# A change to a kernel

A Trainium2 kernel in raw Bass. Each change is traced through the code before it is run; then its result is given, and at the end why.

## The inputs

From the reference program:

~~~python
kernel_name = 'mk_decoder_postln_d1_seqx_r8_f45a67'
~~~

The reference program's inputs, by name, type and shape:

~~~text
x: float32 [64, 64, 128]
ctx_1024: float32 [64, 64, 128]
L0_attn_w_qc: float32 [128, 32]
L0_attn_w_qup: float32 [32, 512]
L0_attn_w_k: float32 [128, 64]
L0_attn_w_v: float32 [128, 64]
L0_attn_g_qnorm: float32 [64]
L0_attn_g_knorm: float32 [64]
L0_attn_w_gate: float32 [64, 3]
L0_attn_b_gate: float32 [3]
L0_attn_sink_logit: float32 [8]
L0_attn_w_out_group: float32 [2, 256, 64]
L0_attn_w_out: float32 [128, 128]
L0_xattn_Wq: float32 [128, 128]
L0_xattn_bq: float32 [128]
L0_xattn_Wk: float32 [128, 128]
L0_xattn_bk: float32 [128]
L0_xattn_Wv: float32 [128, 128]
L0_xattn_bv: float32 [128]
L0_xattn_Wo: float32 [128, 128]
L0_xattn_bo: float32 [128]
L0_ffn_norm_scale: float32 [128]
L0_ffn_gate_w: float32 [128, 8]
L0_ffn_gate_b: float32 [8]
L0_ffn_mlp1_w: float32 [8, 128, 512]
L0_ffn_mlp1_b: float32 [8, 512]
L0_ffn_mlp2_w: float32 [8, 256, 128]
L0_ffn_mlp2_b: float32 [8, 128]
~~~

## The kernel

This version passes the check below. Parts that the changes do not touch are left out, as marked.

~~~python
import math
import numpy as np
import concourse.bass as bass
from concourse import mybir
from concourse.alu_op_type import AluOpType as ALU
from contextlib import ExitStack
F32 = mybir.dt.float32
BF16 = mybir.dt.bfloat16
F32R = mybir.dt.float32r
U32 = mybir.dt.uint32
I32 = mybir.dt.int32
HIGH = 0xFFFFF000
ACT = mybir.ActivationFunctionType
AX = mybir.AxisListType
P = 128
T = 64
NEG = -1.0e30
CAP = 4096
TRASH = 2 * CAP
ROW = P + 2
SPLIT = 20
PARTS = ((0, SPLIT), (SPLIT, CAP // P - SPLIT))
PART_PAIRS = tuple(n + 4 for t, n in PARTS)
PAIRS = sum(PART_PAIRS)
LISTS = (0, 8 * P * SPLIT + P)
DISP = 8 * CAP + 2 * P
SIGMA7 = 1.0 / (1.0 + math.exp(-1.702 * 7.0))
class Count:
    def __init__(self, eng, sem):
        self.eng, self.sem, self.n, self.shift = eng, sem, 0, None
    def add(self, ins):
        self.n += 1
        ins.then_inc(self.sem, 1)
        return self.n
    def upto(self, n):
        self.eng.wait_ge(self.sem, n if self.shift is None else self.shift + n)
    def settle(self):
        self.upto(self.n)
class Tile:
    def __init__(self, at, lag):
        i, u, unroll, tiles = at
        self.i, self.c, self.unroll = i, u - lag, unroll
        self.static = isinstance(i, int)
        self.t = i * unroll + self.c
        self.live = not self.static or 0 <= self.t < tiles
        self.u2, self.u4 = self.c % 2, self.c % 4
    def wait(self, eng, sem, per=1):
        eng.wait_ge(sem, (self.t + 1) * per)
    def free(self, eng, sem, ahead, per=1):
        if not self.static or self.t >= ahead:
            eng.wait_ge(sem, (self.t + 1 - ahead) * per)
    def ring(self, sems, back=0):
        return sems[(self.c - back) % len(sems)]
    def wait_ring(self, eng, sems, per, back=0):
        if not self.static or self.t >= back:
            n = len(sems)
            eng.wait_ge(self.ring(sems, back), (self.i * (self.unroll // n) + (self.c - back) // n + 1) * per)
def unrolled(slot, tiles, lags, unroll):
    for s in range(tiles + lags):
        slot((s // unroll, s % unroll, unroll, tiles))
TABLES = {"table": 2 * 64 + 2 * 64 + 1 + 3 + 3 + 8 + 32 + 32 + 4 * 69 + P, "table64": 512 + 2 * P, "table32": P + 512}
def columns(ap, *widths):
    ends = [sum(widths[:i + 1]) for i in range(len(widths))]
    return [ap[:, e - w:e] for e, w in zip(ends, widths)]
def attention(nc, x, xT, table, table64, table32, v_dram, x1, tiles, later, disp):
    H, D, W = 8, 64, 69
    GW = 4 * W
    LAG, U = 9, 4
    with ExitStack() as ctx:
        def sb(name, shape, dt=F32):
            return ctx.enter_context(nc.sbuf_tensor("a_" + name, shape, dt))
        def sem(name):
            return ctx.enter_context(nc.semaphore("a_" + name))
# ... lines 74 to 81 left out
        wc = sb("wc", [P, 4, P])
        gg = sb("gg", [P, 2, D])
        wg = sb("wg", [P, 3])
        maskb = sb("maskb", [P, GW], BF16)
        idb = sb("idb", [P, P], BF16)
        halfneg = sb("halfneg", [P, 16])
        xTt = sb("xTt", [P, 2, P])
        xt = sb("xt", [P, 2, P])
        qk = sb("qk", [P, 4, 10, D])
        sq = sb("sq", [P, 2, 9, D])
        ta = sb("ta", [P, 9, 32])
        tb = sb("tb", [P, 9, 32])
        ss = sb("ss", [P, 9])
        ms = sb("ms", [P, 2, 10])
        rinv = sb("rinv", [P, 4, 10])
        kd = sb("kd", [P, 2, 2, D])
        VB = sb("VB", [P, 4, 2, P])
        qT = sb("qT", [P, 2, 4, P])
        KB = sb("KB", [P, 2, 2, W])
        mx = sb("mx", [P, H])
        s5 = sb("s5", [P, 2, H, 5])
        gl = sb("gl", [P, H, 3])
        nbg = sb("nbg", [P, 3])
        nb = sb("nb", [P, 2, H])
        u3 = sb("u3", [P, H, 3])
        mc = sb("mc", [P, H])
        arg = sb("arg", [P, 2, H, 7])
        ex = sb("ex", [P, 2, H, 7])
        den = sb("den", [P, 2, H, 3])
# ... lines 111 to 117 left out
        E = sb("E", [P, 4, H, D])
        Pm = sb("Pm", [P, 2, H, D])
        PT = sb("PT", [P, 4, P])
        mT = sb("mT", [P, 4, P])
        r = sb("r", [P, 2, P])
        st = sb("st", [P, 6])
        mv = sb("mv", [P, 2, 2])
        ve = sb("ve", [P, 1])
        rs = sb("rs", [P, 2])
        xo = sb("xo", [P, 2, P])
        ps = ctx.enter_context(nc.psum_tensor("a_ps", [P, 8, 512], F32))
        flat = ps[:, 0:2, :].rearrange("p a b -> p (a b)")
        ps_qk = flat[:, 0:9 * D].rearrange("p (h d) -> p h d", d=D)
        ps_qkv = flat[:, 0:10 * D].rearrange("p (h d) -> p h d", d=D)
        ps_y = ps[:, 1, 256:256 + P]
        ps_qT, ps_kT = ps[:, 2, :], ps[:, 3, 0:P]
        ps_S = ps[:, 4:6, 0:GW]
        ps_Sh = ps_S.rearrange("p a (h w) -> p a h w", w=W)
        ps_PT, ps_mT = ps[:, 6, :], ps[:, 7, :]
        loaded, factors_in = sem("loaded"), sem("factors_in")
        made = sem("made")
        prods, weights_kept = sem("prods"), sem("weights_kept")
        xT_in, x_in, stored = ([sem(f"{k}{i}") for i in range(2)] for k in ("xT_in", "x_in", "stored"))
        v_spread, v_kept = ([sem(f"{k}{i}") for i in range(4)] for k in ("v_spread", "v_kept"))
        sined, scores_kept, gate_args = sem("sined"), sem("scores_kept"), sem("gate_args")
        projected, kqv_copied, squared = sem("projected"), sem("kqv_copied"), sem("squared")
        roped, mean_sq, inv_rms, k_normed = sem("roped"), sem("mean_sq"), sem("inv_rms"), sem("k_normed")
        turned, qT_copied, kT_copied, k_means = sem("turned"), sem("qT_copied"), sem("kT_copied"), sem("k_means")
        scored, maxed, exped, args, small_exp = sem("scored"), sem("maxed"), sem("exped"), sem("args"), sem("small_exp")
        mixing, mixed, P_turned, PT_copied = sem("mixing"), sem("mixed"), sem("P_turned"), sem("PT_copied")
        summed, mT_copied, y_done, y_added = sem("summed"), sem("mT_copied"), sem("y_done"), sem("y_added")
        ln_var, ln_rstd, x1_done = sem("ln_var"), sem("ln_rstd"), sem("x1_done")
        dve_n, pool_n = sem("dve_n"), sem("pool_n")
        NLOAD = 2
        def rstd(t):
            if t + 7 < tiles:
                return rinv[:, (t + 7) % 4, 9:10], inv_rms, t + 8
            return rs[:, t % 2:t % 2 + 1], ln_rstd, t + 8 - tiles
        block = ctx.enter_context(nc.Block())
        @block.sync
        def _(sp):
# ... lines 159 to 163 left out
            def slot(at):
                a = Tile(at, 0)
                n = a.t - 7 - later.FILLS
                if a.live and 0 <= n < len(later.loads):
                    dst, src = later.loads[n]
                    sp.dma_start(dst, src).then_inc(later.loaded, 16)
                if a.live and 6 <= a.t < 6 + later.FILLS:
                    c = a.t - 6
                    if c == 0:
                        sp.wait_ge(later.pattern_made, 2)
                    sp.dma_start(disp[c * later.CHUNK:(c + 1) * later.CHUNK, :].rearrange("(p j) d -> p (j d)", p=P),
                                 later.pattern).then_inc(later.filled, 16)
                if a.live and a.t == 6 + later.FILLS:
                    sp.dma_start(disp[8 * CAP:, :].rearrange("(p j) d -> p (j d)", p=P), later.pattern[:, 0:2 * ROW]).then_inc(later.filled, 16)
                if a.live:
                    a.free(sp, projected, 2)
                    sp.dma_start(xTt[:, a.u2, :], xT[:, bass.ds(a.t * P, P)]).then_inc(a.ring(xT_in), 16)
                b = Tile(at, 1)
                if b.live:
                    b.wait(sp, kqv_copied)
                    sp.dma_start(v_dram[bass.ds(b.t * P, P), :], qk[:, b.u4, 9, :]).then_inc(b.ring(v_kept), 16)
                e = Tile(at, 5)
                if e.live:
                    e.wait_ring(sp, v_kept, 16)
                    e.free(sp, summed, 4)
                    for q in range(2):
                        for h in range(2):
                            sp.dma_start(VB[D * h:D * h + D, e.u4, q, D * h:D * h + D],
                                         v_dram[bass.ds(e.t * P + D * q, D), :]).then_inc(e.ring(v_spread), 16)
                f = Tile(at, 7)
                if f.live:
                    f.free(sp, y_added, 2)
                    sp.dma_start(xt[:, f.u2, :], x[bass.ds(f.t * P, P), :]).then_inc(f.ring(x_in), 16)
                g = Tile(at, 10)
                if g.live:
                    g.wait(sp, x1_done)
                    sp.dma_start(x1[bass.ds(g.t * P, P), :], xo[:, g.u2, :]).then_inc(g.ring(stored), 16)
# ... lines 201 to 204 left out
        def _(pe):
# ... lines 206 to 209 left out
            def output_product():
                for c in range(4):
                    g, f = c // 2, (c % 2) * P
                    last = nc.tensor.matmul(ps_mT[:, c * P:(c + 1) * P], wogT[:, g, f:f + P], wout[:, g, :],
                                            start=True, stop=True)
                last.then_inc(prods, 1)
            def slot(at):
# ... lines 217 to 225 left out
                if e.live:
# ... lines 227 to 234 left out
                    for c in range(4):
                        for g in range(2):
                            for q in range(2):
                                last = nc.tensor.matmul(
# ... lines 239 to 241 left out
                                    start=False, stop=True, skip_group_check=True)
                    last.then_inc(scored, 1)
                if d.live:
                    d.wait(pe, roped)
                    d.wait(pe, k_normed)
                    d.free(pe, qT_copied, 1)
# ... lines 248 to 251 left out
                    nc.tensor.transpose(ps_kT, kd[:, d.u2, :, :].rearrange("p h d -> p (h d)"),
                                        idf[:, :]).then_inc(turned, 1)
                if k.live:
                    k.wait(pe, mT_copied)
                    k.free(pe, y_added, 1)
                    before = Tile(at, 1)
                    if before.live:
                        before.wait(pe, squared)
                    for c in range(4):
                        last = nc.tensor.matmul(ps_y, mT[:, c, :], wc[:, c, :], start=(c == 0), stop=(c == 3))
# ... lines 262 to 285 left out
        def _(act):
            act.wait_ge(prods, 1)
            nc.scalar.activation(wqkv[:, 0:512], ps_qT, ACT.Copy).then_inc(weights_kept, 1)
            def slot(at):
                a, d, e, h = (Tile(at, n) for n in (0, 3, 4, 7))
                if h.live:
                    h.wait(act, P_turned)
                    h.free(act, summed, 1)
                    nc.scalar.activation(PT[:, :, :].rearrange("p c t -> p (c t)"), ps_PT,
                                         ACT.Copy).then_inc(PT_copied, 1)
                if d.live:
                    d.wait(act, turned)
                    d.free(act, scored, 2)
                    nc.scalar.activation(qT[:, d.u2, :, :].rearrange("p c t -> p (c t)"), ps_qT,
                                         ACT.Copy).then_inc(qT_copied, 1)
                    nc.scalar.activation(KB[:, d.u2, :, 0:D], ps_kT.rearrange("p (b k) -> p b k", b=2),
                                         ACT.Copy).then_inc(kT_copied, 1)
                if e.live:
                    e.wait(act, maxed)
                    e.free(act, mixed, 4)
                    e.free(act, mixing, 2)
                    for g in range(H):
                        last = nc.scalar.activation(E[:, e.u4, g, :], ps_Sh[:, g % 2, g // 2, 0:D], ACT.Exp,
                                                    bias=nb[:, e.u2, g:g + 1], scale=rinv[:, e.u4, g:g + 1],
                                                    accum_out=den[:, e.u2, g, 1:2])
                    last.then_inc(exped, 1)
                    e.wait(act, args)
                    e.wait(act, gate_args)
                    nc.scalar.activation(ex[:, e.u2, :, :], arg[:, e.u2, :, :], ACT.Exp).then_inc(small_exp, 1)
                if a.live:
                    a.wait(act, projected)
                    a.free(act, turned, 4)
                    a.wait_ring(act, v_kept, 16, back=4)
                    nc.scalar.activation(qk[:, a.u4, :, :], ps_qkv, ACT.Copy).then_inc(kqv_copied, 1)
                    a.free(act, mean_sq, 2)
                    nc.scalar.activation(sq[:, a.u2, :, :], ps_qk, ACT.Square).then_inc(squared, 1)
                    if a.t == 0:
                        act.wait_ge(prods, 2)
                        nc.scalar.activation(wc[:, :, :].rearrange("p c n -> p (c n)"), ps_mT,
                                             ACT.Copy).then_inc(weights_kept, 1)
                if h.live:
                    h.wait(act, summed)
                    h.free(act, y_done, 1)
                    nc.scalar.activation(mT[:, :, :].rearrange("p c t -> p (c t)"), ps_mT,
                                         ACT.Copy).then_inc(mT_copied, 1)
            unrolled(slot, tiles, LAG, U)
        @block.gpsimd
        def _(pool):
            n = Count(pool, pool_n)
            G = nc.gpsimd
            n.add(G.memset(halfneg[:, :], -0.5))
            G.memset(later.blank, 0.0).then_inc(later.pattern_made, 1)
            pool.wait_ge(later.pattern_made, 1)
# ... lines 339 to 341 left out
            G.memset(later.ones[:, :], 1.0).then_inc(later.cleared, 1)
            G.memset(later.halfneg[:, :], -0.5).then_inc(later.cleared, 1)
            G.memset(later.onesb[:, :], 1.0).then_inc(later.cleared, 1)
            G.memset(later.Bs[:, :], 0.0).then_inc(later.cleared, 1)
# ... lines 346 to 352 left out
            def slot(at):
                b, e, f, k = (Tile(at, n) for n in (1, 4, 6, 8))
                if f.live:
                    f.wait(pool, mixing)
                    f.free(pool, P_turned, 2)
                    c = n.add(G.tensor_tensor(
                        Pm[:, f.u2, :, :], E[:, f.u4, :, :],
                        pa[:, f.u2, :].unsqueeze(2).to_broadcast([P, H, D]), ALU.mult))
                    n.upto(c)
                    Pv = Pm[:, f.u2, :, :].rearrange("p h (n k) -> p (h n) k", n=2)
                    G.tensor_tensor(
                        Pv, Pv, pc[:, f.u2, :, :].rearrange("p h n -> p (h n)").unsqueeze(2)
                        .to_broadcast([P, 2 * H, 32]), ALU.add).then_inc(mixed, 1)
                if b.live:
                    b.wait(pool, kqv_copied)
                    b.free(pool, roped, 1)
                    q = qk[:, b.u4, 0:9, :]
                    G.tensor_tensor(tb[:, :, :].rearrange("p h (w k) -> p h w k", w=2),
                                    q[:, :, 0:32].rearrange("p h (w k) -> p h w k", w=2)[:, :, ::-1, :],
                                    sin[:, :].rearrange("p (w k) -> p w k", w=2).unsqueeze(1).to_broadcast([P, 9, 2, 16]),
                                    ALU.mult).then_inc(sined, 1)
                if e.live:
                    e.wait(pool, scores_kept)
                    e.free(pool, small_exp, 2)
                    c = n.add(G.tensor_tensor(gl[:, :, :], s5[:, e.u2, :, 2:5],
                                              rinv[:, e.u4, 0:H].unsqueeze(2).to_broadcast([P, H, 3]), ALU.mult))
                    n.upto(c)
                    G.tensor_tensor(arg[:, e.u2, :, 4:7], nbg[:, :].unsqueeze(1).to_broadcast([P, H, 3]),
                                    gl[:, :, :], ALU.subtract).then_inc(gate_args, 1)
                if k.live:
                    k.wait(pool, ln_var)
                if k.live and not b.live:
                    G.tensor_tensor(rs[:, k.u2:k.u2 + 1], ve[:, :], halfneg[:, 0:1], ALU.pow).then_inc(ln_rstd, 1)
                if b.live:
                    b.wait(pool, mean_sq)
                    b.free(pool, exped, 4)
                    b.free(pool, x1_done, 11)
                    w = 10 if k.live else 9
                    G.tensor_tensor(rinv[:, b.u4, 0:w], ms[:, b.u2, 0:w], halfneg[:, 0:w],
                                    ALU.pow).then_inc(inv_rms, 1)
            unrolled(slot, tiles, LAG, U)
        @block.vector
        def _(dve):
            n = Count(dve, dve_n)
            V = nc.vector
            n.add(V.memset(VB[:, :, :, :], 0.0))
            dve.wait_ge(loaded, 16 * NLOAD)
            n.add(V.tensor_copy(idb[:, :], idf[:, :]))
            n.add(V.tensor_copy(maskb[:, :], maskf[:, :]))
            n.add(V.tensor_copy(u3[:, :, 2], snk[:, :]))
            for h in range(2):
                n.add(V.scalar_tensor_tensor(gg[:, h, :], gq[:, :], D ** -0.5, gk[:, :], ALU.mult, ALU.mult))
            n.add(V.tensor_scalar(wg[:, :], wgate[:, :], gqc[:, 0:1], None, ALU.mult))
            n.settle()
            n.add(V.tensor_copy(KB[:, :, :, 66:69].rearrange("p b q w -> p (b q) w"),
                                wg[:, :].unsqueeze(1).to_broadcast([P, 4, 3])))
            n.settle()
            dve.sem_inc(made, 1)
            def slot(at):
                b, c, d, e, f, k, l = (Tile(at, m) for m in (1, 2, 3, 4, 5, 8, 9))
                if e.live:
                    e.wait(dve, scored)
                    n_max = n.add(V.tensor_reduce(mx[:, :].rearrange("p (h a) -> p a h", a=2),
                                                  ps_Sh[:, :, :, 0:D], AX.X, ALU.max))
                    e.free(dve, gate_args, 2)
                    V.tensor_copy(s5[:, e.u2, :, :].rearrange("p (h a) w -> p a h w", a=2),
                                  ps_Sh[:, :, :, D:W]).then_inc(scores_kept, 1)
                    n.upto(n_max)
                    e.wait(dve, inv_rms)
                    e.free(dve, exped, 2)
                    V.scalar_tensor_tensor(nb[:, e.u2, :], mx[:, :], -1.0, rinv[:, e.u4, 0:H], ALU.mult,
                                           ALU.mult).then_inc(maxed, 1)
                if k.live:
                    k.wait(dve, y_done)
                    k.wait_ring(dve, x_in, 16)
                    k.free(dve, x1_done, 2)
                    V.tensor_tensor(r[:, k.u2, :], ps_y, xt[:, k.u2, :], ALU.add).then_inc(y_added, 1)
                if b.live:
                    b.wait(dve, squared)
                    n_ss = n.add(V.tensor_reduce(ss[:, :], sq[:, b.u2, :, :], AX.X, ALU.add))
                if k.live:
                    k.wait(dve, y_added)
                    n_bn = n.add(V.bn_stats(st[:, :], r[:, k.u2, :]))
                if b.live:
                    n.upto(n_ss)
                    b.free(dve, inv_rms, 2)
                    V.tensor_scalar(ms[:, b.u2, 0:9], ss[:, :], 1.0 / D, 1e-6, ALU.mult, ALU.add).then_inc(mean_sq, 1)
                if k.live:
                    n.upto(n_bn)
                    n_mv = n.add(V.bn_aggr(mv[:, k.u2, :], st[:, :]))
                if d.live:
                    d.wait(dve, kT_copied)
                    V.tensor_reduce(KB[:, d.u2, :, 64:66],
                                    KB[:, d.u2, :, 0:D].rearrange("p b (n k) -> p b n k", n=2),
                                    AX.X, ALU.add).then_inc(k_means, 1)
                if k.live:
                    n.upto(n_mv)
                    if b.live and b.t >= 2:
                        dve.wait_ge(inv_rms, b.t - 1)
                    if not b.live:
                        dve.wait_ge(ln_rstd, max(k.t + 7 - tiles, 0))
                    V.tensor_scalar(ms[:, b.u2, 9:10] if b.live else ve[:, :], mv[:, k.u2, 1:2], 1e-5, None,
                                    ALU.add).then_inc(ln_var, 1)
                if l.live:
                    inv_std, done, count = rstd(l.t)
                    dve.wait_ge(done, count)
                    l.wait_ring(dve, stored, 16, back=2)
                    V.tensor_scalar(xo[:, l.u2, :], r[:, l.u2, :], mv[:, l.u2, 0:1], inv_std,
                                    ALU.subtract, ALU.mult).then_inc(x1_done, 1)
                if e.live:
                    e.wait(dve, scores_kept)
                    n_un = n.add(V.scalar_tensor_tensor(
                        u3[:, :, 0:2], s5[:, e.u2, :, 0:2], 1.0 / 32,
                        rinv[:, e.u4, 0:H].unsqueeze(2).to_broadcast([P, H, 2]), ALU.mult, ALU.mult))
                if b.live:
                    b.wait(dve, kqv_copied)
                    q = qk[:, b.u4, 0:9, :]
                    n_ta = n.add(V.tensor_tensor(ta[:, :, :], q[:, :, 0:32],
                                                 cos[:, :].unsqueeze(1).to_broadcast([P, 9, 32]), ALU.mult))
                if e.live:
                    n.upto(n_un)
                    n_mc = n.add(V.tensor_reduce(mc[:, :], u3[:, :, :], AX.X, ALU.max))
                    e.wait(dve, maxed)
                    e.free(dve, small_exp, 2)
                    n.add(V.tensor_tensor(arg[:, e.u2, :, 3], snk[:, :], nb[:, e.u2, :], ALU.add))
                if c.live:
                    c.wait(dve, inv_rms)
                    c.wait(dve, roped)
                    c.free(dve, turned, 2)
                    V.scalar_tensor_tensor(kd[:, c.u2, :, :], qk[:, c.u4, 8:9, :].to_broadcast([P, 2, D]),
                                           rinv[:, c.u4, 8:9], gg[:, :, :], ALU.mult,
                                           ALU.mult).then_inc(k_normed, 1)
                if e.live:
# ... lines 486 to 488 left out
                if b.live:
                    n.upto(n_ta)
                    b.wait(dve, sined)
                    V.tensor_tensor(q[:, :, 0:32], ta[:, :, :], tb[:, :, :], ALU.add).then_inc(roped, 1)
                if e.live:
                    n.upto(n_arg)
# ... lines 495 to 518 left out
class Later:
    FILL = 16
    FILLS = 8 * CAP // (P * FILL)
    CHUNK = P * FILL
    WIDTH = 5 * P + 8 + 4 + 6 * 8 + 3 + P + 4 + 8 * 2 * P
    def __init__(self, nc, ctx, ap):
        E, I = 8, 256
        def sb(name, shape, dt=F32):
            return ctx.enter_context(nc.sbuf_tensor("l_" + name, shape, dt))
        def sem(name):
            return ctx.enter_context(nc.semaphore("l_" + name))
# ... lines 530 to 553 left out
        self.halfneg = sb("halfneg", [P, 4])
# ... lines 555 to 566 left out
def cross_attention(nc, ctx, ps, x1, ctxT, biases, disp, block_table, tiles, later):
    H, D, T = 16, 8, 64
    LAG, U = 28, 4
    BATCHES = ((0, 8), (8, 8), (16, 4), (20, 4), (24, 4), (28, 4))
# ... lines 571 to 581 left out
    def sb(name, shape, dt=F32):
        return ctx.enter_context(nc.sbuf_tensor("x_" + name, shape, dt))
    def sem(name):
        return ctx.enter_context(nc.semaphore("x_" + name))
# ... lines 586 to 595 left out
    R = later.R
# ... lines 597 to 608 left out
    M = sb("M", [P, 2, 8, 8])
# ... lines 610 to 613 left out
    nb = sb("nb", [P, 8])
# ... lines 615 to 628 left out
    KB = later.keys.rearrange("p (b q c k) -> p b q c k", b=3, q=2, c=8)
    mx = sb("mx", [P, H])
    sh = later.shifted[:, 0:2 * H * T].rearrange("p (b h k) -> p b h k", b=2, h=H)
    E = later.weights.rearrange("p (b h k) -> p b h k", b=2, h=H)
    PT = sb("PT", [P, 8, P])
# ... lines 634 to 640 left out
    mv = sb("mv", [P, 2, 2])
    ve = sb("ve", [P, 2, 2])
# ... lines 643 to 663 left out
    scored, shifted, exped = sem("scored"), sem("shifted"), sem("exped")
# ... lines 665 to 667 left out
    ln_var, ln_rstd = sem("ln_var"), sem("ln_rstd")
    dve_n = sem("dve_n")
    scattered = later.scattered
    def step_of(at):
        return at[0] * U + at[1]
    def fourth(sems, t):
        return sems[t % 4], 16 * (t // 4 + 1)
    def store_table(sp, part):
        sp.wait_ge(table_made, 2 * part + 2)
        sp.dma_start(block_table[part * P:part * P + P, :], eri[:, part, :]).then_inc(later.table_stored[part], 16)
    def send_row(pool, t):
        B = batch_of[t]
        j = t - BATCHES[B][0]
        if t == 0:
            pool.wait_ge(later.pattern_made, 3)
        pool.wait_ge(placed, B + 1)
        for k_ in range(2):
            nc.gpsimd.indirect_dma_start(
                out=disp[:, :], out_offset=bass.IndirectOffsetOnAxis(ap=pos[:, B, k_, j:j + 1], axis=0),
                in_=R[:, t, k_, :], in_offset=None).then_inc(scattered[part_of(B)], 16)
    def sync(sp):
        def slot(at):
            a, h = (Tile(at, n) for n in (0, 9))
            if a.live:
                a.free(sp, x_turned, 4)
                sp.dma_start(xa[:, a.u4, :], x1[a.t * P:a.t * P + P, :]).then_inc(xa_in[a.u4], 16)
                a.free(sp, v_projected, 8)
                sp.dma_start(ct[:, a.t % 8, :], ctxT[:, a.t * P:a.t * P + P]).then_inc(ct_in[a.u4], 16)
            if a.static and a.t == 0:
                sp.wait_ge(prepared, 2)
                for r_ in (0, 32, 64):
                    sp.dma_start(Braw[r_:r_ + 8, :], biases).then_inc(B_in, 16)
            if h.live:
                h.free(sp, residual, 2)
                sp.dma_start(xb[:, h.u2, :], x1[h.t * P:h.t * P + P, :]).then_inc(h.ring(xb_in), 16)
        unrolled(slot, tiles, LAG, U)
        store_table(sp, 0)
    def tensor(pe):
# ... lines 706 to 711 left out
        def slot(at):
# ... lines 713 to 728 left out
            if d.live:
# ... lines 730 to 732 left out
                for g in range(2):
                    s = slice(T * g, T * g + T)
                    for q in range(2):
                        last = nc.tensor.matmul(
                            ps_S[T * q:T * q + T, 8 * g:8 * g + 8, :].rearrange("p h k -> p (h k)"),
                            qT[s, d.t % 6, T * q:T * q + T],
                            KB[s, d.t % 3, q, :, :].rearrange("p h k -> p (h k)"), start=True, stop=True)
                last.then_inc(scored, 1)
            if a.live:
                pe.wait_ge(*fourth(xa_in, a.t))
# ... lines 743 to 748 left out
            if a.live:
                nc.tensor.transpose(ps_x, xa[:, a.u4, :], idf[:, :]).then_inc(x_turned, 1)
            if h.live:
                nc.tensor.transpose(ps_oT, o_[:, h.u2, :], idf[:, :]).then_inc(o_turned, 1)
# ... lines 753 to 783 left out
            if z.t in last_of:
                B = last_of[z.t]
# ... lines 786 to 813 left out
        def tally(part):
            B = (firsts, len(BATCHES))[part]
            pe.wait_ge(rank_read, B)
            pe.wait_ge(counted, B + 1)
            nc.tensor.matmul(ps_cnt, later.onesb[:, :], cum[:, B + part, :], start=True, stop=True).then_inc(tallied, 1)
        unrolled(slot, tiles, LAG, U)
        tally(1)
    def scalar(act):
        def slot(at):
            a, b, v, e, f, h, m, w, z = (Tile(at, n) for n in (0, 1, 4, 6, 7, 9, 12, 1, 16))
            if z.t in last_of:
                B = last_of[z.t]
# ... lines 826 to 828 left out
            if e.live:
                e.wait(act, shifted)
                e.free(act, P_turned, 2)
                nc.scalar.activation(E[:, e.u2, :, :], sh[:, e.u2, :, :], ACT.Exp,
                                     scale=D ** -0.5).then_inc(exped, 1)
            if f.live:
                f.wait(act, P_turned)
                f.free(act, summed, 1)
                nc.scalar.activation(PT[:, :, :], ps_PT, ACT.Copy).then_inc(PT_ready, 1)
            if a.live:
                a.wait(act, x_turned)
                if h.live:
                    h.wait(act, o_turned)
                a.free(act, projected, 2)
                nc.scalar.activation(x1T[:, a.u2, :], ps_x, ACT.Copy).then_inc(x1T_ready, 1)
            if h.live:
                h.wait(act, o_turned)
                h.free(act, y_done, 2)
                nc.scalar.activation(oT[:, h.u2, :], ps_oT, ACT.Copy).then_inc(oT_ready, 1)
            if b.live:
                b.wait(act, projected)
                b.free(act, scored, 6)
                b.free(act, k_spread, 4)
                nc.scalar.activation(kT[:, b.u4, :], ps_k, ACT.Identity, bias=bkc[:, :]).then_inc(k_ready, 1)
                nc.scalar.activation(qT[:, b.t % 6, :], ps_q, ACT.Identity, bias=bqc[:, :]).then_inc(q_ready, 1)
            if v.live:
# ... lines 855 to 863 left out
            if m.live:
                m.wait(act, t_turned)
                m.free(act, logits, 2)
                nc.scalar.activation(tT[:, m.u2, :], ps_t, ACT.Copy).then_inc(tT_ready, 1)
            if 0 <= w.t < 8:
                e_ = w.t
                nc.scalar.activation(later.W1[:, e_, :], later.W1[:, e_, :], ACT.Copy,
                                     scale=later.ns[:, :]).then_inc(W1_scaled, 1)
            if 2 <= w.t < 10:
                e_ = w.t - 2
                act.wait_ge(W1_cut, e_ + 1)
                nc.scalar.activation(later.W1h[:, e_, :], W1c[:, e_ % 2, :], ACT.Copy).then_inc(later.W1_high, 1)
            if w.t == 15:
                act.wait_ge(B_rest, 1)
                nc.scalar.activation(Bpart[:, 0, :], Braw[:, :], ACT.Copy).then_inc(B_part, 1)
                nc.scalar.activation(later.Bs[0:8, :], Braw[0:8, :], ACT.Copy).then_inc(later.B_made, 1)
            if w.t == 17:
                act.wait_ge(B_rest, 2)
                nc.scalar.activation(Bpart[:, 1, :], Brest[:, 0, :], ACT.Copy).then_inc(B_part, 1)
                nc.scalar.activation(later.Bs[32:40, :], Brest[32:40, 0, :], ACT.Copy).then_inc(later.B_made, 1)
            if w.t == 19:
                act.wait_ge(B_rest, 3)
                nc.scalar.activation(later.Bs[64:72, :], Brest[64:72, 1, :], ACT.Copy).then_inc(later.B_made, 1)
        act.wait_ge(later.loaded, later.all_loaded)
        act.wait_ge(later.cleared, 7)
        unrolled(slot, tiles, LAG, U)
    def gpsimd(pool):
        G = nc.gpsimd
# ... lines 892 to 895 left out
        def slot(at):
            c, h, k, w = (Tile(at, n) for n in (3, 9, 10, 2))
            if c.live:
                c.wait(pool, k_ready)
                c.free(pool, scored, 3)
                G.tensor_tensor(
                    KB[:, c.t % 3, :, :, :],
                    kT[:, c.u4, :].rearrange("p (b k) -> p b k", b=2).unsqueeze(2).to_broadcast([P, 2, 8, T]),
                    hm[:, :].unsqueeze(1).unsqueeze(3).to_broadcast([P, 2, 8, T]),
                    ALU.mult).then_inc(k_spread, 1)
            if k.live:
                k.wait(pool, ln_var)
                G.tensor_tensor(later.rs[:, k.t, :], ve[:, k.u2, :], later.halfneg[:, 0:2],
                                ALU.pow).then_inc(ln_rstd, 1)
            if h.live:
                h.wait_ring(pool, xb_in, 16)
                h.free(pool, y_added, 2)
                G.tensor_tensor(xr[:, h.u2, :], xb[:, h.u2, :], bob[:, :], ALU.add).then_inc(residual, 1)
            if 0 <= w.t < 8:
                e = w.t
                pool.wait_ge(W1_cut, e + 1)
                G.tensor_tensor(later.W1l[:, e, :], later.W1[:, e, :], W1c[:, e % 2, :],
                                ALU.subtract).then_inc(later.W1_low, 1)
            for t in scatter_at[step_of(at)]:
                send_row(pool, t)
        unrolled(slot, tiles, LAG, U)
    def vector(dve):
        n = later.count = Count(dve, dve_n)
        mark = [0]
        V = nc.vector
# ... lines 926 to 929 left out
        V.memset(Braw[:, :], 0.0).then_inc(prepared, 1)
        V.tensor_scalar(gw[:, :], later.gw[:, :], later.ns[:, :], None, ALU.mult).then_inc(prepared, 1)
        n.add(V.tensor_copy(upper[:, :], later.upper[:, :]))
        n.add(V.memset(one8[:, :], 1.0))
# ... lines 934 to 937 left out
        def slot(at):
# ... lines 939 to 1000 left out
            if d.live:
                d.wait(dve, scored)
                n_mx = n.add(V.tensor_reduce(mx[:, :], ps_S, AX.X, ALU.max))
            if phase == 0:
# ... lines 1005 to 1044 left out
            if k.live:
                n.upto(n_mv)
                V.scalar_tensor_tensor(ve[:, k.u2, :], later.vscale[:, :], mv[:, k.u2, 1:2], later.voff[:, :],
                                       ALU.mult, ALU.add).then_inc(ln_var, 1)
            if phase == 0:
                n.upto(mark[0])
# ... lines 1051 to 1075 left out
            if w.t == 14:
                dve.wait_ge(B_in, 48)
                V.tensor_scalar(Braw[:, 256:512], Braw[:, 256:512], 1.0, None, ALU.add).then_inc(B_rest, 1)
            if w.t == 16:
                dve.wait_ge(B_part, 1)
# ... lines 1081 to 1086 left out
        def count(part):
            dve.wait_ge(tallied, part + 1)
            V.tensor_scalar(ni[:, :], ps_cnt, float(P - 1), None, ALU.add).then_inc(tally_read, 1)
        def table(part):
            cap = P * PARTS[part][1]
# ... lines 1092 to 1104 left out
            n.add(V.tensor_reduce(er[:, 1:2], wm[:, :], AX.X, ALU.add))
            V.tensor_scalar(eri[:, part, 0:1], er[:, 0:1], 7.0, None, ALU.min).then_inc(table_made, 1)
            n.settle()
            V.tensor_scalar(eri[:, part, 1:2], er[:, 1:2], later.brow[part], float(LISTS[part] + 8 * cap), ALU.add,
# ... lines 1109 to 1116 left out
def experts(nc, ctx, ps, disp, block_table, Y, out, tiles, later, store_table, late, send_row):
    E, I = 8, 256
    NB, G, Q = 16, 4, 72
    groups = tiles // G
    PA = PART_PAIRS[0]
    early = SPLIT // G
    TAIL = PA + 4
    def sb(name, shape, dt=F32):
        return ctx.enter_context(nc.sbuf_tensor("m_" + name, shape, dt))
    def sem(name):
        return ctx.enter_context(nc.semaphore("m_" + name))
# ... lines 1128 to 1142 left out
    mv = sb("mv", [P, 2, G, 2])
    ve = sb("ve", [P, 2, G])
# ... lines 1145 to 1158 left out
    doubled, totalled, ln_var, ln_rstd, shifted, out_done = (
        sem(k) for k in ("doubled", "totalled", "ln_var", "ln_rstd", "shifted", "out_done"))
    waited = tuple(2 * 16 * n for t, n in PARTS)
    def part_of(p):
        return 0 if p < PA else 1
    def entry(b):
        return b if b < 2 * PA else P + b - 2 * PA
    def landed(q):
        return kept[q % 4], 32 * (q // 4 + 1)
    def rows_of(k, t, n):
        return Y[k * CAP:(k + 1) * CAP, :].rearrange("(p t) d -> p t d", p=P)[:, t:t + n, :]
    def total(g):
        return ps[:, g - early, :]
    def tiles_of(g):
        return slice(G * g, G * g + G)
    def sync(sp):
        def store(g):
            sp.wait_ge(out_done, g + 1)
            sp.dma_start(out[G * P * g:G * P * (g + 1), :].rearrange("(t p) d -> p t d", p=P),
                         xo[:, g % 2, :, :]).then_inc(stored[g % 2], 16)
        rows = {}
        def find(p):
            if p in (0, PA):
                sp.wait_ge(later.table_stored[part_of(p)], 16)
            for b in (2 * p, 2 * p + 1):
                rows[b] = sp.value_load(block_table[entry(b):entry(b) + 1, 1:2], min_val=0, max_val=8 * CAP + P)
# ... lines 1185 to 1218 left out
        def load_experts(p):
            if p in (0, PA):
                pe.wait_ge(later.table_stored[part_of(p)], 16)
            for b in (2 * p, 2 * p + 1):
                expert[b] = pe.value_load(block_table[entry(b):entry(b) + 1, 0:1], min_val=0, max_val=E - 1)
        def turn_rows(p):
            pe.wait_ge(blk_in[p % 4], 32 * (p // 4 + 1))
            if p >= 2:
                pe.wait_ge(t_low, p - 1)
            for j in range(2):
                last = nc.tensor.transpose(ps_t[:, p % 2, j, :], blk[:, (2 * p + j) % NB, 0:P], idf[:, :])
            last.then_inc(t_turned, 1)
# ... lines 1231 to 1296 left out
    def scalar(act):
        def finish(t):
            g = t // G
            if t % G == 0:
                act.wait_ge(shifted, g + 1)
                if g >= 2:
                    act.wait_ge(stored[g % 2], 16 * (g // 2))
            src = Ya[:, t, :] if g < early else total(g)[:, t % G * P:(t % G + 1) * P]
            last = nc.scalar.activation(xo[:, g % 2, t % G, :], src, ACT.Identity,
                                        bias=nmr[:, g % 2, t % G:t % G + 1], scale=rs[:, g % 2, t % G:t % G + 1])
            if t % G == G - 1:
                last.then_inc(out_done, 1)
        def high(p):
            act.wait_ge(t_cut, p + 1)
            if p >= 2:
                act.wait_ge(up, p - 1)
            nc.scalar.activation(th[:, p % 2, :, :], tTc[:, p % 2, :, :], ACT.Copy).then_inc(t_high, 1)
        finished = range(2 * (PAIRS + 2 - TAIL - 6))
        high(0)
        high(1)
        for s in range(PAIRS + 2):
            p, q, u = s, s - 2, s - 1
            if p < PAIRS:
# ... lines 1320 to 1322 left out
                nc.scalar.activation(sg[:, p % 2, :, :], ps_g[:, p % 2, :, :], ACT.Sigmoid,
                                     scale=1.702).then_inc(gated, 1)
            if q >= 0:
                act.wait_ge(down, q + 1)
# ... lines 1327 to 1336 left out
            if t < (SPLIT if s < PA else tiles):
                nc.scalar.activation(later.XO[:, t, :], later.XO[:, t, :], ACT.Copy,
                                     scale=later.c2[:, t:t + 1]).then_inc(doubled, 1)
            if 0 <= u < PAIRS:
                act.wait_ge(h_turned, u + 1)
                if u >= 2:
                    act.wait_ge(down, u - 1)
                nc.scalar.activation(hT[:, u % 2, :, :], ps_h, ACT.Copy).then_inc(hT_ready, 1)
            for t in (2 * (s - TAIL - 6), 2 * (s - TAIL - 6) + 1):
                if t in finished:
# ... lines 1347 to 1353 left out
    def gpsimd(pool):
        G_ = nc.gpsimd
        def sum_part(g):
            pool.wait_ge(doubled, G * g + G)
            pool.wait_ge(rows_in[g], 32)
            G_.tensor_tensor(Ya[:, tiles_of(g), :], later.XO[:, tiles_of(g), :], Ya[:, tiles_of(g), :],
                             ALU.add).then_inc(totalled, 1)
        def power(g):
            pool.wait_ge(ln_var, g + 1)
            if g >= 2:
                pool.wait_ge(out_done, g - 1)
            G_.tensor_tensor(rs[:, g % 2, :], ve[:, g % 2, :], later.halfneg[:, :], ALU.pow).then_inc(ln_rstd, 1)
        for q in range(PAIRS):
            for t in late[0:3] if q == 0 else late[3 + q // 2:4 + q // 2] if q % 2 else ():
# ... lines 1368 to 1371 left out
            for j in range(2):
                G_.indirect_dma_start(
                    out=Y[:, :], out_offset=bass.IndirectOffsetOnAxis(
                        ap=blk[:, (2 * q + j) % NB, P:P + 1].bitcast(I32), axis=0),
                    in_=y[:, q % 4, j, :], in_offset=None, bounds_check=TRASH - 1, oob_is_err=False).then_inc(kept[q % 4], 16)
            g, odd = divmod(q - TAIL, 2)
            if odd == 0:
# ... lines 1379 to 1384 left out
    def vector(dve):
        n = later.count
        V = nc.vector
        def split(p):
            dve.wait_ge(t_turned, p + 1)
            if p >= 2:
                dve.wait_ge(t_high, p - 1)
                dve.wait_ge(t_low, p - 1)
            V.tensor_scalar(tTc[:, p % 2, :, :].bitcast(U32), ps_t[:, p % 2, :, :].bitcast(U32), HIGH, None,
                            ALU.bitwise_and).then_inc(t_cut, 1)
            dve.wait_ge(t_cut, p + 1)
            if p >= 2:
                dve.wait_ge(up, p - 1)
            V.tensor_tensor(tl[:, p % 2, :, :], ps_t[:, p % 2, :, :], tTc[:, p % 2, :, :], ALU.subtract).then_inc(t_low, 1)
        def shift(g):
            dve.wait_ge(ln_rstd, g + 1)
            if g >= 2:
                dve.wait_ge(out_done, g - 1)
            V.scalar_tensor_tensor(nmr[:, g % 2, :], mv[:, g % 2, :, 0], -1.0, rs[:, g % 2, :], ALU.mult,
                                   ALU.mult).then_inc(shifted, 1)
        def measure(g):
# ... lines 1406 to 1419 left out
            n.settle()
            V.tensor_scalar(ve[:, g % 2, :], mv[:, g % 2, :, 1], 1e-5, None, ALU.add).then_inc(ln_var, 1)
        split(0)
        split(1)
# ... lines 1424 to 1451 left out
def build(nc, ap, out):
# ... lines 1453 to 1455 left out
    def scratch(name, shape, dt=F32):
        return nc.dram_tensor(name, shape, dt, kind="Internal").ap()
# ... lines 1458 to 1460 left out
    Y = scratch("y_dram", (TRASH, P))
    with ExitStack() as ctx:
        later = Later(nc, ctx, ap)
        attention(nc, *(ap[k] for k in ("x", "xT", "table", "table64", "table32")), v_dram, x1, tiles, later, disp)
        ps = ctx.enter_context(nc.psum_tensor("ps", [P, 8, 512], F32))
# ... lines 1466 to 1469 left out
        def _(sp):
            first[0](sp)
            then[0](sp)
        @block.tensor
        def _(pe):
            first[1](pe)
            then[1](pe)
        @block.scalar
        def _(act):
            first[2](act)
            then[2](act)
        @block.gpsimd
        def _(pool):
            first[3](pool)
            then[3](pool)
        @block.vector
        def _(dve):
            first[4](dve)
            then[4](dve)
def rope_tables():
    half = 16
    inv = (np.float32(1.0) / np.float32(10000.0) ** (np.arange(half, dtype=np.float32) * np.float32(2.0) / np.float32(32))).astype(np.float32)
    ang = np.arange(T, dtype=np.float32)[:, None] * inv[None, :]
    c, s = np.cos(ang).astype(np.float32), np.sin(ang).astype(np.float32)
    return np.tile(np.concatenate([c, c], 1), (2, 1)), np.tile(np.concatenate([-s, s], 1), (2, 1))
def mask_table():
    q = np.arange(P)[:, None] % T
    k = np.arange(T)[None, :]
    keys = np.where(k <= q, 0.0, NEG)
    blocks = np.where((np.arange(2)[None, :] + 1) * 32 - 1 <= q, 0.0, NEG)
    one = np.concatenate([keys, blocks, np.zeros((P, 3))], 1)
    return np.tile(one, (1, 4)).astype(np.float32)
def head_mask_table():
    return (np.arange(P)[:, None] // 8 % 8 == np.arange(8)[None, :]).astype(np.float32)
def expert_rows():
    p = np.arange(P)[:, None]
    return ((p % 32 == np.arange(8)[None, :]) & (p < 96)).astype(np.float32)
def rank_table():
    return np.broadcast_to(8.0 - np.arange(8), (P, 8)).astype(np.float32)
_OUT = (64, 64, 128)
def kernel(**inputs):
# ... lines 1511 to 1540 left out
    ap = {k: nc.dram_tensor(f"in_{k}", v.shape, mybir.dt.from_np(v.dtype), kind="ExternalInput").ap()
          for k, v in arrays.items()}
    out = nc.dram_tensor("out_x", (x.shape[0], P), F32, kind="ExternalOutput").ap()
# ... lines 1544 to 1547 left out
~~~

## The check

Each version is built for the chip and then run in the instruction-level simulator with its race detector on. The run must end, and the outputs must be finite and agree with the reference within bounds. A version can fail by a data race, a semaphore race, a deadlock, NaN or inf, wrong values, a read of memory that it has not written, or a refusal by the build. The simulator fills memory that was never written with NaN and refuses most reads of bytes that still belong to an earlier tile. The race detector takes semaphore waits and drains, with what follows from them, as order. Queue order serves between TensorE's matmuls and transposes, except in the row-tile case below; on another engine it does not order a compute instruction's write after an earlier compute instruction's read, whatever the distance. It also counts as data races, when nothing orders them, two engines on one PSUM bank and 32-partition quadrant, reads included; two matmuls from different row tiles of one tiling mode into one bank and quadrant; and two Pool instructions in which different Q7 cores both read or both write the same 16 partitions, the cores being counted from each operand's start partition. A wait on an engine's compute instruction covers its earlier compute instructions. Most reads of SBUF or PSUM bytes last written under another tensor's name are refused, padding included.

## Change 1, to the kernel above

~~~diff
--- before.py
+++ after.py
@@ -91,14 +91,12 @@
         sq = sb("sq", [P, 2, 9, D])
         ta = sb("ta", [P, 9, 32])
         tb = sb("tb", [P, 9, 32])
-        ss = sb("ss", [P, 9])
         ms = sb("ms", [P, 2, 10])
         rinv = sb("rinv", [P, 4, 10])
         kd = sb("kd", [P, 2, 2, D])
         VB = sb("VB", [P, 4, 2, P])
         qT = sb("qT", [P, 2, 4, P])
         KB = sb("KB", [P, 2, 2, W])
-        mx = sb("mx", [P, H])
         s5 = sb("s5", [P, 2, H, 5])
         gl = sb("gl", [P, H, 3])
         nbg = sb("nbg", [P, 3])
@@ -133,6 +131,7 @@
         ps_qT, ps_kT = ps[:, 2, :], ps[:, 3, 0:P]
         ps_S = ps[:, 4:6, 0:GW]
         ps_Sh = ps_S.rearrange("p a (h w) -> p a h w", w=W)
+        ps_mx = ps[:, 4, 320:320 + H]
         ps_PT, ps_mT = ps[:, 6, :], ps[:, 7, :]
         loaded, factors_in = sem("loaded"), sem("factors_in")
         made = sem("made")
@@ -298,8 +297,6 @@
                     d.free(act, scored, 2)
                     nc.scalar.activation(qT[:, d.u2, :, :].rearrange("p c t -> p (c t)"), ps_qT,
                                          ACT.Copy).then_inc(qT_copied, 1)
-                    nc.scalar.activation(KB[:, d.u2, :, 0:D], ps_kT.rearrange("p (b k) -> p b k", b=2),
-                                         ACT.Copy).then_inc(kT_copied, 1)
                 if e.live:
                     e.wait(act, maxed)
                     e.free(act, mixed, 4)
@@ -318,7 +315,8 @@
                     a.wait_ring(act, v_kept, 16, back=4)
                     nc.scalar.activation(qk[:, a.u4, :, :], ps_qkv, ACT.Copy).then_inc(kqv_copied, 1)
                     a.free(act, mean_sq, 2)
-                    nc.scalar.activation(sq[:, a.u2, :, :], ps_qk, ACT.Square).then_inc(squared, 1)
+                    nc.scalar.activation(sq[:, a.u2, :, :], ps_qk, ACT.Square,
+                                     scale=D ** -0.5).then_inc(squared, 1)
                     if a.t == 0:
                         act.wait_ge(prods, 2)
                         nc.scalar.activation(wc[:, :, :].rearrange("p c n -> p (c n)"), ps_mT,
@@ -388,7 +386,7 @@
                     b.free(pool, exped, 4)
                     b.free(pool, x1_done, 11)
                     w = 10 if k.live else 9
-                    G.tensor_tensor(rinv[:, b.u4, 0:w], ms[:, b.u2, 0:w], halfneg[:, 0:w],
+                    G.tensor_scalar(rinv[:, b.u4, 0:w], ms[:, b.u2, 0:w], 1e-6, -0.5, ALU.add,
                                     ALU.pow).then_inc(inv_rms, 1)
             unrolled(slot, tiles, LAG, U)
         @block.vector
@@ -412,7 +410,7 @@
                 b, c, d, e, f, k, l = (Tile(at, m) for m in (1, 2, 3, 4, 5, 8, 9))
                 if e.live:
                     e.wait(dve, scored)
-                    n_max = n.add(V.tensor_reduce(mx[:, :].rearrange("p (h a) -> p a h", a=2),
+                    n_max = n.add(V.tensor_reduce(ps_mx.rearrange("p (h a) -> p a h", a=2),
                                                   ps_Sh[:, :, :, 0:D], AX.X, ALU.max))
                     e.free(dve, gate_args, 2)
                     V.tensor_copy(s5[:, e.u2, :, :].rearrange("p (h a) w -> p a h w", a=2),
@@ -420,7 +418,7 @@
                     n.upto(n_max)
                     e.wait(dve, inv_rms)
                     e.free(dve, exped, 2)
-                    V.scalar_tensor_tensor(nb[:, e.u2, :], mx[:, :], -1.0, rinv[:, e.u4, 0:H], ALU.mult,
+                    V.scalar_tensor_tensor(nb[:, e.u2, :], ps_mx, -1.0, rinv[:, e.u4, 0:H], ALU.mult,
                                            ALU.mult).then_inc(maxed, 1)
                 if k.live:
                     k.wait(dve, y_done)
@@ -429,18 +427,19 @@
                     V.tensor_tensor(r[:, k.u2, :], ps_y, xt[:, k.u2, :], ALU.add).then_inc(y_added, 1)
                 if b.live:
                     b.wait(dve, squared)
-                    n_ss = n.add(V.tensor_reduce(ss[:, :], sq[:, b.u2, :, :], AX.X, ALU.add))
+                    b.free(dve, inv_rms, 2)
+                    V.tensor_reduce(ms[:, b.u2, 0:9], sq[:, b.u2, :, :], AX.X, ALU.add).then_inc(mean_sq, 1)
                 if k.live:
                     k.wait(dve, y_added)
                     n_bn = n.add(V.bn_stats(st[:, :], r[:, k.u2, :]))
-                if b.live:
-                    n.upto(n_ss)
-                    b.free(dve, inv_rms, 2)
-                    V.tensor_scalar(ms[:, b.u2, 0:9], ss[:, :], 1.0 / D, 1e-6, ALU.mult, ALU.add).then_inc(mean_sq, 1)
                 if k.live:
                     n.upto(n_bn)
                     n_mv = n.add(V.bn_aggr(mv[:, k.u2, :], st[:, :]))
                 if d.live:
+                    d.wait(dve, turned)
+                    d.free(dve, scored, 2)
+                    V.tensor_copy(KB[:, d.u2, :, 0:D],
+                                  ps_kT.rearrange("p (b k) -> p b k", b=2)).then_inc(kT_copied, 1)
                     d.wait(dve, kT_copied)
                     V.tensor_reduce(KB[:, d.u2, :, 64:66],
                                     KB[:, d.u2, :, 0:D].rearrange("p b (n k) -> p b n k", n=2),
@@ -451,8 +450,8 @@
                         dve.wait_ge(inv_rms, b.t - 1)
                     if not b.live:
                         dve.wait_ge(ln_rstd, max(k.t + 7 - tiles, 0))
-                    V.tensor_scalar(ms[:, b.u2, 9:10] if b.live else ve[:, :], mv[:, k.u2, 1:2], 1e-5, None,
-                                    ALU.add).then_inc(ln_var, 1)
+                    V.tensor_scalar(ms[:, b.u2, 9:10] if b.live else ve[:, :], mv[:, k.u2, 1:2],
+                                    9e-6 if b.live else 1e-5, None, ALU.add).then_inc(ln_var, 1)
                 if l.live:
                     inv_std, done, count = rstd(l.t)
                     dve.wait_ge(done, count)
~~~

### Trace

1. The hunks in order.
 - `ss` and `mx` are dropped from SBUF in `attention`.
 - `ps_mx = ps[:, 4, 320:328]` is added in PSUM bank 4.
 - ACT loses the copy of `ps_kT` (bank 3) into `KB[..., 0:D]` and its increment of `kT_copied`.
 - The ACT `Square` into `sq` gains `scale=D ** -0.5`.
 - Pool's `inv_rms` becomes `tensor_scalar` with add 1e-6, then pow -0.5.
 - The DVE max writes `ps_mx`, and the `nb` product reads it.
 - The DVE reduce of `sq` writes `ms[:, b.u2, 0:9]` and increments `mean_sq`. `b.free(dve, inv_rms, 2)` moves ahead of it. The `tensor_scalar` and `n.upto(n_ss)` are removed.
 - DVE gains the `KB` copy, with waits on `turned` and `scored`.
 - The constant for `ms[..., 9]` becomes 9e-6 while `b` is live.

2. Is `ps_mx` legal and inside its bank? Columns 320 to 327 are bytes 1280 to 1311 of a 2048-byte bank. `ps_S` takes columns 0:276 of banks 4 and 5, so the two do not overlap. The output is fp32, which the Trainium skill's PSUM page allows VectorE to write. `scalar_tensor_tensor(nb, ps_mx, -1.0, rinv)` has one PSUM tensor input, under the one-input limit. The shapes are [P,2,4] from a [P,2,4,64] reduce, which match. A `first_mm` in bank 4 clears bits, not data. The operands are legal.

3. Does `ps_mx` collide with another engine in bank 4? The DVE accesses are the max, the `s5` copy and the `nb` product, and the last increments `maxed`. ACT runs `e.wait(act, maxed)` before its Exp reads of bank 4. PE's guard before the next scores is in omitted lines, but it must cover the ACT reads of `ps_S`, and `exped` follows `maxed`. The read of `ps_mx` waits through `n.upto(n_max)`. The next tile's max overwrites it after `e.wait(dve, maxed)` later in the earlier slot. This closes.

4. Are the numbers kept? ACT gives (x/8)^2 = x^2/64, so the sum over 64 is the mean square. Pool adds 1e-6 and raises to -0.5, as before. Column 9 holds var + 9e-6, and Pool makes it var + 1e-5. With `b` not live, `ve` gets 1e-5 and goes through the unchanged `halfneg` pow. The width `w` is 10 only when `k` is live. The values agree within rounding.

5. Are the `ms` and `sq` hazards held? For b.t = 2, DVE waits `inv_rms >= 1`, so Pool has read slot 0 of `ms`. Pool reads after `mean_sq >= b.t+1`, and for column 9 after `ln_var`. ACT rewrites `sq[a.u2]` after `mean_sq` of tile a.t-2, and that increment now sits on the very reduce that reads `sq`. The moved wait needs Pool work of tile b.t-2, two slots back, so no cycle forms.

6. Is the moved `KB` copy ordered? The kT transpose increments `turned`, and `d.wait(dve, turned)` waits for d.t+1. `d.free(dve, scored, 2)` holds the overwrite of `KB[d.u2]` until PE has scored tile d.t-2. The mean reduce waits `kT_copied` on the copy itself. `turned(d)` needs `roped(d)` and `k_normed(d)` from DVE slots d+1 and d+2, while the wait is in slot d+3, so there is no deadlock. `kT_copied` now has DVE as its only incrementer. Whether PE's omitted score waits name `qT_copied` cannot be seen, so nothing is rested on it.

7. What did the removed `n.upto(n_ss)` also order? A wait on an engine's compute instruction covers its earlier compute instructions, so this one made every DVE instruction issued before the `ss` reduce complete, the previous slot's `roped` add included. The candidates include single buffers reused across slots, such as `st`, `ta`, `mc`, `u3`. For `st`, `bn_aggr` reads it and `n.upto(n_mv)` in the same slot closes it. `mc` and `u3` belong to `e`, and each later `e` slot waits on `scores_kept` and on `maxed`, issued after the previous slot's work.

8. The buffer `ta` is `[P, 9, 32]`, with no double slot. Its writer is `n_ta = n.add(V.tensor_tensor(ta[:, :, :], q[:, :, 0:32], ...))`. Its reader is `V.tensor_tensor(q[:, :, 0:32], ta[:, :, :], tb[:, :, :], ALU.add).then_inc(roped, 1)`. The reader at tile t is in slot t+1 and the next writer is in slot t+2. Which wait lies between them?

9. Slot 1 has b.t = 0. DVE reduces `sq`, writes `ta`, waits `n_ta` and `sined`, then issues the add that reads `ta`. The trailing printed block is under `e.live`, with e.t = -3. The omitted tail of the slot cannot be inspected.

10. Slot 2 has b.t = 1, c.t = 0, d.t = -1, e.t = -2, k.t = -6. In order:
 - `b.wait(dve, squared)` waits 2, from ACT. ACT's tile 1 printed waits are `projected`, with `turned`, `v_kept` and `mean_sq` frees that are all inactive at t = 1. None involves `roped`.
 - `b.free(dve, inv_rms, 2)` issues nothing, since 1 < 2.
 - The `sq` reduce is issued with an increment of `mean_sq`, which DVE does not wait on.
 - The `k`, `d`, `l` and `e` blocks are dead, so the `kT_copied` wait is absent.
 - `b.wait(dve, kqv_copied)` waits 2, from ACT's tile 1 copy, again without `roped`.
 - The write of `ta` for tile 1 is issued.
 The `roped` wait, `c.wait(dve, roped)`, comes only after this write. Before the change `n.upto(n_ss)` stood between and covered the tile 0 add. Now no printed wait does.

11. Does another engine carry the order? Pool runs `b.free(pool, roped, 1)` before `sined` of tile 1, but DVE's `b.wait(dve, sined)` is after the `ta` write. The tile 1 projection in PE precedes the turning work that needs `roped`. Nothing shown returns to DVE in time. By the check's rule, queue order on DVE does not order a write after an earlier read, so the tile 0 read of `ta` and the tile 1 write are unordered.

12. A middle trip, slot 20 with b.t = 19 and d.t = 17: `d.wait(dve, kT_copied)` waits on the DVE copy issued in that slot, after the tile 18 add, so the later `ta` write is covered. Slot 3 (d.t = 0) is covered the same way. In the last `b` slot `d` is also live and covers it. The exposure is slot 2 alone.

13. Weighing. The operands, values, PSUM placement and `KB` move hold on the printed lines. The one fault found is the lost write-after-read order on `ta` at tile 1, present on every run since the waits are fixed. The omitted end of the DVE slot is one place where a covering wait could stand. The forecast is a data race reported on `a_ta`.

Verdict before the run: it fails with a data race (chance of passing: 10 in 100).

### Result

The version was refused by the build.

~~~text
AssertionError: tensor_scalar on nc.gpsimd: op0=add and op1=pow must each be one of bypass, add, subtract, mult, max, min, is_equal, is_gt, is_ge, is_le, is_lt, the Pool engine's TENSOR_SCALAR op set (neuron-cc: NCC_IXCG966 "Instruction engine check failed (Pool)"; a bit-vector op pair is a Vector-engine-only form there, NCC_IBIR766). not_equal and the bit-vector ops run on nc.vector.tensor_scalar; divide, pow, mod and abs_max on neither engine's tensor_scalar
  line 330, in attention: @block.gpsimd
  line 391, in _: unrolled(slot, tiles, LAG, U)
  line 60, in unrolled: slot((s // unroll, s % unroll, unroll, tiles))
  line 389, in slot: G.tensor_scalar(rinv[:, b.u4, 0:w], ms[:, b.u2, 0:w], 1e-6, -0.5, ALU.add,
~~~

## Trying a fix

The message refuses the Pool `G.tensor_scalar` that writes `rinv[:, b.u4, 0:w]`: `op0=add` is in the Pool engine's set, `op1=pow` is not. The change set this off by folding the 1e-6 into the power. The old `G.tensor_tensor` with `halfneg` had `ALU.pow` accepted, and the DVE had already added 1e-6. A repair must keep the addition on Pool, since `ms[:, b.u2, 0:9]` now holds the bare mean square, and take the power by `tensor_tensor`. Two instructions on `rinv` need a completion wait between them. No other printed Pool `tensor_scalar` takes a power. Steps 8 to 11 already found a second slip of the change, hidden by the refusal: at b.t = 1 nothing orders the write of `ta` after the tile 0 read. A wait on `roped` before that write supplies it.

~~~diff
--- before.py
+++ after.py
@@ -387,5 +387,7 @@
                     b.free(pool, x1_done, 11)
                     w = 10 if k.live else 9
-                    G.tensor_scalar(rinv[:, b.u4, 0:w], ms[:, b.u2, 0:w], 1e-6, -0.5, ALU.add,
+                    c = n.add(G.tensor_scalar(rinv[:, b.u4, 0:w], ms[:, b.u2, 0:w], 1e-6, None, ALU.add))
+                    n.upto(c)
+                    G.tensor_tensor(rinv[:, b.u4, 0:w], rinv[:, b.u4, 0:w], halfneg[:, 0:w],
                                     ALU.pow).then_inc(inv_rms, 1)
             unrolled(slot, tiles, LAG, U)
@@ -466,4 +468,5 @@
                 if b.live:
                     b.wait(dve, kqv_copied)
+                    b.free(dve, roped, 1)
                     q = qk[:, b.u4, 0:9, :]
                     n_ta = n.add(V.tensor_tensor(ta[:, :, :], q[:, :, 0:32],
~~~

Pool now uses `add` alone, then the accepted `tensor_tensor` power. `n.upto(c)` orders the pair, and `inv_rms` on the second covers the read of `ms`. `b.free(dve, roped, 1)` asks for b.t increments, all issued in earlier DVE slots, so it cannot deadlock. The main risk is the removed ACT copy: PE's left-out score waits may have relied on `kT_copied` or `k_means` to cover the `qT` copy too, and then a race on `a_qT` would show. Chance of passing: 66 in 100.

The patched version passed the check.

The run confirms that `add` alone and a `tensor_tensor` power build, and that the patched version passes, though not run on a chip. It cures the refusal; the single Pool instruction is given up. "must keep the addition on Pool" is false: the DVE added 1e-6 before. "nothing orders the write" holds for printed lines only. The `roped` wait was not tested alone, and from b.t = 2 it repeats order already held.

## Why change 1 failed

The rule comes from the message: a Pool `tensor_scalar` accepts a listed set of ops, and the power is outside it on either engine's form. Before the change the power ran as a `tensor_tensor` against a tensor of -0.5. For the hidden slip, the check's own rule decides: DVE queue order does not put a write after an earlier read, and `n.upto(n_ss)` had covered that read.

On a chip. The build refuses this version, so no program exists and nothing reaches a chip.

The trace in hindsight. Step 4 went wrong. It says "Pool adds 1e-6 and raises to -0.5, as before", checks the arithmetic, and never asks whether Pool's `tensor_scalar` accepts `pow`. Its "as before" holds for the values only, since the DVE added the 1e-6 before. Step 2 tested operand legality only for `ps_mx`, yet step 13 declares that "The operands" hold. The verdict therefore forecast a data race, and the version never got past the build. The printed code gave a warning: the other printed Pool powers, for `rs` and `later.rs`, use `G.tensor_tensor` with a tensor of -0.5. Nothing printed shows `pow` through `tensor_scalar`; the op set itself had to be known.

The second fault, in steps 8 to 12, was never run by itself, since the build stopped first. The printed waits support it, though the end of the DVE slot is left out. The patched version does not have it: its `b.free(dve, roped, 1)` waits for `roped` 1 before the tile 1 write of `ta`. Its pass does not show that the race would have been reported without that line.

To carry over. When a change swaps one instruction form for another, such as `tensor_tensor` for `tensor_scalar`, check every ALU op against the set that the new form accepts on its engine before checking the arithmetic. Here, on Pool, `pow` went through as `tensor_tensor` and was refused as `tensor_scalar`.
